# A change to a kernel

A Trainium2 kernel in raw Bass. Each change is traced through the code before it is run; then its result is given, and at the end why.

## The inputs

The reference program's inputs, by name, type and shape:

~~~text
dense_ctx: float32 [512, 16]
ids: int32 [512, 32]
tbl_0: float32 [125000, 32]
tbl_1: float32 [125000, 32]
tbl_2: float32 [1250, 32]
tbl_3: float32 [125000, 32]
tbl_4: float32 [1250, 32]
tbl_5: float32 [1250, 32]
tbl_6: float32 [1000, 32]
tbl_7: float32 [1250, 32]
tbl_8: float32 [1000, 32]
tbl_9: float32 [12500, 32]
tbl_10: float32 [1250, 32]
tbl_11: float32 [125000, 32]
tbl_12: float32 [1000, 32]
tbl_13: float32 [125000, 32]
tbl_14: float32 [125000, 32]
tbl_15: float32 [125000, 32]
tbl_16: float32 [1000, 32]
tbl_17: float32 [1000, 32]
tbl_18: float32 [12500, 32]
tbl_19: float32 [1000, 32]
tbl_20: float32 [1250, 32]
tbl_21: float32 [1000, 32]
tbl_22: float32 [1000, 32]
tbl_23: float32 [1000, 32]
tbl_24: float32 [1000, 32]
tbl_25: float32 [1000, 32]
tbl_26: float32 [1250, 32]
tbl_27: float32 [12500, 32]
tbl_28: float32 [1250, 32]
tbl_29: float32 [1000, 32]
tbl_30: float32 [1000, 32]
tbl_31: float32 [1250, 32]
W_top1: float32 [272, 512]
b_top1: float32 [512]
W_top2: float32 [512, 256]
b_top2: float32 [256]
W_top3: float32 [256, 1]
L0_rec_W0: float32 [1024, 128]
L0_rec_W1: float32 [4096, 128]
~~~

## The kernel

This version passes the check below.

~~~python
from contextlib import ExitStack
import concourse.bass as bass
from concourse import mybir
FP32 = mybir.dt.float32
INT32 = mybir.dt.int32
ALU = mybir.AluOpType
ACT = mybir.ActivationFunctionType
P = 128
B, F, D = 512, 32, 32
J = 128
CTX = 16
N1, N2 = 512, 256
T = B // P
Q = P // D
G = P // Q
HALF = F // 2
F4 = F // 4
BANK = 512
NEAR_PAIRS = 2 * F4 * (F4 - 1)
NEAR = NEAR_PAIRS + HALF
SQ = F4 * F4
FAR = 2 * SQ
PAIRS = NEAR + FAR
CROSS = HALF * HALF
LW = SQ + CROSS + HALF + SQ
WIDE = F + HALF
SIDE = P // 2
QUAD = BANK // P
QPC = 2
GC = QPC * QUAD
X = GC * Q
CT = P // X
NC = T * CT
SLOTS = 2
KEPT = 2 * CT
HPB = BANK // J
NF, NN = HALF // HPB, F // HPB
SQUARED = F4
M1, M2 = N1 // P, N2 // P
def build(nc, dense_ctx, ids, table, starts, w_top1, b_top1, w_top2, b_top2, w_top3, w0, w1, out):
    with ExitStack() as ctx:
        def sbuf(name, shape, dt=FP32):
            return ctx.enter_context(nc.sbuf_tensor(name, shape, dt))
        def sem(name):
            return ctx.enter_context(nc.semaphore(name))
        ids_sb = sbuf("ids_sb", [P, T * G], INT32)
        idx = sbuf("idx", [P, T * G], INT32)
        start_row = sbuf("start_row", [1, Q, F])
        one = sbuf("one", [1, 1])
        rows = sbuf("rows", [P, CT, GC * D])
        stems = sbuf("stems", [P, SLOTS, GC, SIDE])
        blocks = sbuf("blocks", [P, SLOTS, GC, Q, F])
        pairs = sbuf("pairs", [P, SLOTS, GC, PAIRS])
        w1_sb = sbuf("w1_sb", [P, F, J])
        w0_sb = sbuf("w0_sb", [P, F4, J])
        w_near = sbuf("w_near", [P, NEAR])
        w_rest = sbuf("w_rest", [P, LW])
        v_near = sbuf("v_near", [P, F, J])
        v_far = sbuf("v_far", [P, HALF, J])
        v_square = sbuf("v_square", [P, SQUARED, J])
        moved_near = sbuf("moved_near", [P, F, NEAR])
        moved_far = sbuf("moved_far", [P, HALF, P])
        moved_square = sbuf("moved_square", [P, SQUARED, F // SQUARED, F])
        ident = sbuf("ident", [P, P])
        fold = sbuf("fold", [P, X])
        w0_space = sbuf("w0_space", [P, 2 * F * F])
        w0_rows = w0_space[:, 0:F * F].rearrange("p (k j) -> p k j", j=J)
        w0_flat = w0_space[:, F * F:2 * F * F]
        w0_t = w0_flat.rearrange("p (a c) -> p a c", a=F)
        left_space = sbuf("left_space", [P, F * LW])
        left = left_space[:, 0:F * LW]
        near_first = sbuf("near_first", [P, CT * F * X])
        w1_flat = w1_sb[:, :, :].rearrange("p h j -> p (h j)")
        def chunks(flat, start, rows):
            return [flat[:, start + n * rows * X:start + (n + 1) * rows * X].rearrange("p (h x) -> p h x", x=X)
                    for n in range(CT)]
        near_t = chunks(near_first, 0, F) + chunks(left_space, 0, F)
        far_t = chunks(w0_space, 0, HALF) + chunks(left_space, F * P, HALF)
        at = (F + HALF) * P
        field_t = chunks(w1_flat, 0, F4) + chunks(left_space, at, F4)
        square_t = chunks(w1_flat, F4 * P, SQUARED) + chunks(left_space, at + F4 * P, SQUARED)
        at += (F4 + SQUARED) * P
        inter = left_space[:, at:at + 2 * P].rearrange("p (k x) -> p k x", k=2)
        at += 2 * P
        hid1 = left_space[:, at:at + M1 * P].rearrange("p (m x) -> p m x", m=M1)
        at += M1 * P
        hid2 = left_space[:, at:at + M2 * P].rearrange("p (m x) -> p m x", m=M2)
        at += M2 * P
        parts = left_space[:, at:at + 2 * J].rearrange("p (k j) -> p k j", k=2)
        top1 = sbuf("top1", [P, 2, N1])
        top1_ctx = sbuf("top1_ctx", [CTX + 1, N1])
        top2 = sbuf("top2", [P, M1, N2])
        top3 = sbuf("top3", [P, M2])
        bias2 = sbuf("bias2", [P, M2])
        dense = sbuf("dense", [P, T, CTX])
        dense_t = sbuf("dense_t", [CTX + 1, T, P])
        y_row = sbuf("y_row", [1, B])
        psum = ctx.enter_context(nc.psum_tensor("psum", [P, 8, BANK], FP32))
        near_bank = [psum[:, n, :].rearrange("p (x h) -> p h x", h=F) for n in range(QPC)]
        far_bank = psum[:, 2, :].rearrange("p (x h) -> p h x", h=HALF)
        wide_bank = psum[:, 3, :].rearrange("p (x r f) -> p r f x", r=F // F4, f=F4)
        ps_parts = psum[:, 4, 0:2 * J].rearrange("p (k j) -> p k j", k=2)
        ps_x = psum[:, 5, 0:2 * P].rearrange("p (k x) -> p k x", k=2)
        ps_h1 = psum[:, 6, :].rearrange("p (m x) -> p m x", m=M1)
        ps_h2 = psum[:, 6, 0:M2 * P].rearrange("p (m x) -> p m x", m=M2)
        ps_y = psum[0:1, 6, M2 * P:(M2 + 1) * P]
        last_h1 = [psum[:, bank, m * P:(m + 1) * P] for bank in (6, 0) for m in range(M1 // 2)]
        last_h2 = [psum[:, 1 + m, 0:P] for m in range(M2)]
        last_y = psum[0:1, 3, 0:P]
        ps_start = psum[:, 6, 0:1]
        turned = [psum[:, 7, n * GC * F:(n + 1) * GC * F] for n in range(SLOTS)]
        def view(flat, start, *dims):
            return bass.AP(flat.tensor, flat.offset + start, [flat.ap[0], *dims])
        def left_at(h, a, c):
            a, c = min(a, c), max(a, c)
            if a < HALF <= c:
                return h * LW + SQ + a * HALF + c - HALF
            if c < HALF:
                return h * LW + a * F4 + c - F4
            return h * LW + SQ + CROSS + HALF + (a - HALF) * F4 + c - HALF - F4
        def others(quarter):
            half = quarter // 2
            return ((4 * half + 1 - quarter) * F4, F4), ((1 - half) * HALF, HALF)
        def near_row(s, quarter, i):
            return 4 * sum(F4 - r for r in range(1, s)) + quarter * (F4 - s) + i
        ids_loaded = sem("ids_loaded")
        starts_set = sem("starts_set")
        starts_turned = sem("starts_turned")
        idx_ready = sem("idx_ready")
        w0_loaded = [sem(f"w0_loaded{n}") for n in range(2)]
        w1_loaded = [sem(f"w1_loaded{n}") for n in range(4)]
        tower_loaded = sem("tower_loaded")
        ident_cleared = sem("ident_cleared")
        ident_ready = sem("ident_ready")
        fold_ready = sem("fold_ready")
        blocks_cleared = sem("blocks_cleared")
        stems_cleared = sem("stems_cleared")
        gathered = [sem(f"gathered{n}") for n in range(CT)]
        rows_turned = sem("rows_turned")
        stems_ready = sem("stems_ready")
        blocks_ready = sem("blocks_ready")
        products_ready = sem("products_ready")
        w0_turned = sem("w0_turned")
        w0_t_saved = sem("w0_t_saved")
        w0_packed = sem("w0_packed")
        dense_loaded = sem("dense_loaded")
        ones_set = sem("ones_set")
        dense_turned = sem("dense_turned")
        dense_saved = sem("dense_saved")
        w_rest_ready = sem("w_rest_ready")
        w_near_ready = sem("w_near_ready")
        near_cleared = sem("near_cleared")
        square_cleared = sem("square_cleared")
        left_formed = sem("left_formed")
        left_saved = sem("left_saved")
        moved_far_ready = sem("moved_far_ready")
        own_far_added = sem("own_far_added")
        moved_near_ready = sem("moved_near_ready")
        squares_copied = sem("squares_copied")
        moved_square_ready = sem("moved_square_ready")
        v_formed = sem("v_formed")
        v_saved = sem("v_saved")
        v_turned = sem("v_turned")
        v_added = sem("v_added")
        far_formed = sem("far_formed")
        wide_formed = sem("wide_formed")
        near_formed = sem("near_formed")
        near_saved = sem("near_saved")
        far_saved = sem("far_saved")
        fields_saved = sem("fields_saved")
        squares_saved = sem("squares_saved")
        parts_summed = sem("parts_summed")
        parts_saved = sem("parts_saved")
        x_summed = sem("x_summed")
        x_saved = sem("x_saved")
        h1_summed = sem("h1_summed")
        h1_ready = sem("h1_ready")
        h2_summed = sem("h2_summed")
        h2_ready = sem("h2_ready")
        y_summed = sem("y_summed")
        y_saved = sem("y_saved")
        y_stored = sem("y_stored")
        block = ctx.enter_context(nc.Block())
        w0_v = w0.rearrange("(r f c) j -> r c f j", r=Q, f=F4)
        FAR_AT, SQUARE_AT, NEAR_AT = NN, NN + NF, NN + NF + SQUARED // HPB
        STARTS = [start_row[:, :, f] for f in range(F)]
        def v_bank(n):
            return 4 + n % 3
        @block.sync
        def _(sp):
            sp.dma_start(ids_sb[:, :], ids).then_inc(ids_loaded, 16)
            for n in range(2):
                part = slice(n * QUAD, (n + 1) * QUAD)
                sp.dma_start(w0_rows[:, part, :], w0.rearrange("(k p) j -> p k j", p=P)[:, part, :]
                             ).then_inc(w0_loaded[n], 16)
            sp.dma_start(dense[:, :, :], dense_ctx.rearrange("(t p) c -> p t c", p=P)).then_inc(dense_loaded, 16)
            w1_v = w1.rearrange("(h m) j -> m h j", m=J)
            for n in range(4):
                part = slice(n * F4, (n + 1) * F4)
                sp.dma_start(w1_sb[:, part, :], w1_v[:, part, :]).then_inc(w1_loaded[n], 16)
            for r in range(Q):
                sp.dma_start(w0_sb[r * F:(r + 1) * F, :, :], w0_v[r]).then_inc(w0_packed, 16)
            with nc.allow_non_contiguous_dma(reason="a few hundred biases"):
                for dst, src in (
                    (top1[:, :, :], w_top1[0:2 * J, :].rearrange("(k p) n -> p k n", p=P)),
                    (top1_ctx[0:CTX, :], w_top1[2 * J:2 * J + CTX, :]),
                    (top1_ctx[CTX:CTX + 1, :], b_top1.unsqueeze(0)),
                    (top2[:, :, :], w_top2.rearrange("(k p) n -> p k n", p=P)),
                    (top3[:, :], w_top3.rearrange("(k p) n -> p (k n)", p=P)),
                    (bias2[:, :], b_top2.rearrange("(k p) -> p k", p=P)),
                ):
                    sp.dma_start(dst, src).then_inc(tower_loaded, 16)
            sp.wait_ge(y_saved, T)
            sp.dma_start(out.rearrange("b o -> o b"), y_row[:, :]).then_inc(y_stored, 16)
            sp.wait_ge(y_stored, 16)
        @block.gpsimd
        def _(pool):
            for f in range(F // 2, F):
                last = nc.gpsimd.memset(STARTS[f], float(starts[f]))
            last.then_inc(starts_set, 1)
            nc.gpsimd.memset(ident[:, :], 0.0).then_inc(ident_cleared, 1)
            pool.wait_ge(ident_cleared, 1)
            nc.gpsimd.affine_select(out=ident[:, :], in_=ident[:, :], compare_op=ALU.not_equal, fill=1.0,
                                    base=0, pattern=[[-1, P]], channel_multiplier=1).then_inc(ident_ready, 1)
            pool.wait_ge(idx_ready, 1)
            for c in range(NC):
                if c >= CT:
                    pool.wait_ge(rows_turned, c - CT + 1)
                for j in range(GC):
                    g = c * GC + j
                    pool.indirect_dma_start(rows[:, c % CT, j * D:(j + 1) * D], None, table,
                                            bass.IndirectOffsetOnAxis(idx[:, g:g + 1], 0)
                                            ).then_inc(gathered[c % CT], 16)
        @block.vector
        def _(dve):
            nc.vector.memset(one[:, :], 1.0)
            for f in range(F // 2):
                last = nc.vector.memset(STARTS[f], float(starts[f]))
            last.then_inc(starts_set, 1)
            nc.vector.memset(blocks[:, :, :, :, :], 0.0).then_inc(blocks_cleared, 1)
            nc.vector.memset(dense_t[:, :, :], 1.0).then_inc(ones_set, 1)
            dve.wait_ge(starts_turned, 1)
            dve.wait_ge(ids_loaded, 16)
            nc.vector.tensor_scalar(idx[:, :], ids_sb[:, :], ps_start, None, ALU.add).then_inc(idx_ready, 1)
            nc.vector.memset(stems[:, :, :, WIDE:SIDE], 0.0).then_inc(stems_cleared, 1)
            dve.wait_ge(w0_turned, 2)
            nc.vector.tensor_copy(w0_flat[:, BANK:2 * BANK], psum[:, 5, :]).then_inc(w0_t_saved, 1)
            dve.wait_ge(w0_t_saved, 2)
            swapped = w0_t.rearrange("p a c -> p c a")
            for at, first, second in ((0, (0, F4), (F4, HALF)), (SQ, (0, HALF), (HALF, F)),
                                      (LW - SQ, (HALF, HALF + F4), (HALF + F4, F))):
                a, c = slice(*first), slice(*second)
                n = (a.stop - a.start) * (c.stop - c.start)
                nc.vector.tensor_tensor(w_rest[:, at:at + n].rearrange("p (a c) -> p a c", a=a.stop - a.start),
                                        w0_t[:, a, c], swapped[:, a, c], ALU.add)
            nc.vector.tensor_copy(w_rest[:, SQ + CROSS:SQ + CROSS + HALF],
                                  w0_flat[:, HALF * (F + 1):F * F:F + 1]).then_inc(w_rest_ready, 1)
            nc.vector.tensor_copy(w_near[:, NEAR_PAIRS:NEAR], w0_flat[:, 0:HALF * F:F + 1])
            for s in range(1, F4):
                n, start = F4 - s, near_row(s, 0, 0)
                steps = (F4 * (F + 1), 4), (F + 1, n)
                last = nc.vector.tensor_tensor(w_near[:, start:start + 4 * n].rearrange("p (u i) -> p u i", u=4),
                                               view(w0_flat, s, *steps), view(w0_flat, s * F, *steps), ALU.add)
            last.then_inc(w_near_ready, 1)
            near_flat = moved_near[:, :, :].rearrange("p h r -> p (h r)")
            for s in range(1, F4):
                nc.vector.memset(view(near_flat, near_row(s, 0, 0), (F4 * NEAR + F4 - s, 4), (NEAR, F4),
                                      (1, F4 - s)), 0.0)
            last = nc.vector.memset(view(near_flat, NEAR_PAIRS, (F4 * NEAR + F4, 2), (NEAR, F4), (1, F4)), 0.0)
            last.then_inc(near_cleared, 1)
            nc.vector.memset(moved_square[:, :, :, HALF:F], 0.0).then_inc(square_cleared, 1)
            dve.wait_ge(ident_ready, 1)
            nc.vector.tensor_reduce(fold[:, :], ident[:, :].rearrange("p (u x) -> p x u", x=X),
                                    mybir.AxisListType.X, ALU.add).then_inc(fold_ready, 1)
            def left_view(h, a, c, steps):
                here = left_at(h, a, c)
                return view(left, here, *((left_at(h + x, a + y, c + z) - here, n) for (x, y, z), n in steps))
            def form_moved_far(half):
                i, j, c = half * HALF, half * HALF + F4, (1 - half) * HALF
                for n in range(2):
                    dst = moved_far[:, n * F4:(n + 1) * F4, half * SQ:(half + 1) * SQ].rearrange(
                        "p h (i j) -> p h i j", i=F4)
                    last = nc.vector.tensor_tensor(
                        dst,
                        left_view(i, j, c + n * F4, (((0, 0, 1), F4), ((1, 0, 0), F4), ((0, 1, 0), F4))),
                        left_view(j, i, c + n * F4, (((0, 0, 1), F4), ((0, 1, 0), F4), ((1, 0, 0), F4))), ALU.add)
                last.then_inc(moved_far_ready, 1)
            def add_own_far(half):
                dve.wait_ge(moved_far_ready, half + 1)
                i, h = half * HALF, (1 - half) * HALF
                for n in range(2):
                    cols = moved_far[:, n * F4:(n + 1) * F4, half * SQ:(half + 1) * SQ]
                    last = nc.vector.tensor_tensor(
                        cols, cols, left_view(h + n * F4, i, i + F4, (((1, 0, 0), F4), ((0, 0, 1), SQ))), ALU.add)
                last.then_inc(own_far_added, 1)
            def form_moved_near(quarter):
                for s in range(1, F4):
                    n, row = F4 - s, near_row(s, quarter, 0)
                    i, j = quarter * F4, quarter * F4 + s
                    for c, nc_ in others(quarter):
                        last = nc.vector.tensor_tensor(
                            moved_near[:, c:c + nc_, row:row + n],
                            left_view(i, j, c, (((0, 0, 1), nc_), ((1, 1, 0), n) if n > 1 else ((0, 0, 0), 1))),
                            left_view(j, i, c, (((0, 0, 1), nc_), ((1, 1, 0), n) if n > 1 else ((0, 0, 0), 1))),
                            ALU.add)
                return last
            def form_moved_near_squares():
                for quarter in range(2):
                    row, i = NEAR_PAIRS + quarter * F4, quarter * F4
                    for c, n in others(quarter):
                        last = nc.vector.tensor_copy(moved_near[:, c:c + n, row:row + F4],
                                                     left_view(i, i, c, (((0, 0, 1), n), ((1, 1, 0), F4))))
                return last
            def add_own_squares():
                dve.wait_ge(squares_copied, 1)
                for quarter in (2, 3):
                    for h, n in others(quarter):
                        cols = moved_square[:, :, h // SQUARED:(h + n) // SQUARED,
                                            (quarter - 2) * F4:(quarter - 1) * F4].rearrange("p f r i -> p r f i")
                        i = quarter * F4
                        last = nc.vector.tensor_tensor(
                            cols, cols, left_view(i, i, h, (((0, 0, SQUARED), n // SQUARED), ((0, 0, 1), SQUARED),
                                                            ((1, 1, 0), F4))), ALU.add)
                last.then_inc(moved_square_ready, 1)
            def add_moved(k):
                dve.wait_ge(v_saved, k + 1)
                dve.wait_ge(v_turned, k + 1)
                v = v_near[:, k * HPB:(k + 1) * HPB, :].rearrange("p h j -> p (h j)")
                nc.vector.tensor_tensor(v, v, psum[:, v_bank(NEAR_AT + k), :], ALU.add).then_inc(v_added, 1)
            def turn_rows(c):
                dve.wait_ge(gathered[c % CT], (c // CT + 1) * GC * 16)
                if c >= SLOTS:
                    dve.wait_ge(products_ready, c - SLOTS + 1)
                    dve.wait_ge(blocks_ready, c - SLOTS + 1)
                    dve.wait_ge(near_formed, (c - SLOTS + 1) * QPC)
                nc.vector.transpose(stems[:, c % SLOTS, :, 0:F], rows[:, c % CT, :]).then_inc(stems_ready, 1)
                nc.vector.transpose(turned[c % SLOTS], rows[:, c % CT, :]).then_inc(rows_turned, 1)
            def form_products(c):
                dve.wait_ge(rows_turned, c + 1)
                dve.wait_ge(stems_ready, c + 1)
                own = pairs[:, c % SLOTS, :, :]
                by_quarter = turned[c % SLOTS].rearrange("p (g u f) -> p g u f", g=GC, u=4)
                fields = stems[:, c % SLOTS, :, 0:F].rearrange("p g (u f) -> p g u f", u=4)
                for s in range(1, F4):
                    n, start = F4 - s, near_row(s, 0, 0)
                    nc.vector.tensor_tensor(own[:, :, start:start + 4 * n].rearrange("p g (u i) -> p g u i", u=4),
                                            by_quarter[:, :, :, 0:n], fields[:, :, :, s:F4], ALU.mult)
                shape = [P, GC, F4, F4]
                for half in range(2):
                    start = NEAR + half * SQ
                    last = nc.vector.tensor_tensor(
                        own[:, :, start:start + SQ].rearrange("p g (i j) -> p g i j", i=F4),
                        by_quarter[:, :, 2 * half, :].unsqueeze(3).to_broadcast(shape),
                        fields[:, :, 2 * half + 1, :].unsqueeze(2).to_broadcast(shape), ALU.mult)
                last.then_inc(products_ready, 1)
            def save_far(c):
                if c >= KEPT:
                    dve.wait_ge(parts_summed, c - KEPT + 1)
                dve.wait_ge(far_formed, c + 1)
                nc.vector.tensor_copy(far_t[c % KEPT], far_bank).then_inc(far_saved, 1)
                dve.wait_ge(wide_formed, c + 1)
                for side in range(QPC):
                    for k in range(F // F4):
                        last = nc.vector.tensor_copy(
                            field_t[c % KEPT][k * F:(k + 1) * F, :, side * X // 2:(side + 1) * X // 2],
                            wide_bank[side * SIDE:side * SIDE + F, k, :, :])
                last.then_inc(fields_saved, 1)
            turn_rows(0)
            form_products(0)
            dve.wait_ge(near_cleared, 1)
            dve.wait_ge(left_saved, F // 4)
            form_moved_far(0)
            for quarter in range(2):
                form_moved_near(quarter)
            form_moved_near_squares().then_inc(moved_near_ready, 1)
            turn_rows(1)
            form_products(1)
            dve.wait_ge(left_saved, F // 2 * 3 // 4)
            form_moved_near(2)
            dve.wait_ge(left_saved, F // 2)
            form_moved_far(1)
            add_own_far(0)
            add_own_far(1)
            form_moved_near(3).then_inc(moved_near_ready, 1)
            add_own_squares()
            save_far(0)
            turn_rows(2)
            form_products(2)
            save_far(1)
            for k in range(NN):
                add_moved(k)
            for c in range(3, NC):
                save_far(c - 1)
                turn_rows(c)
                form_products(c)
            save_far(NC - 1)
        @block.scalar
        def _(act):
            def form_blocks(c):
                act.wait_ge(stems_ready, c + 1)
                if c >= SLOTS:
                    act.wait_ge(near_formed, (c - SLOTS + 1) * QPC)
                slot = c % SLOTS
                fields = stems[:, slot, :, 0:F]
                nc.scalar.activation(stems[:, slot, :, F:WIDE], fields[:, :, HALF:F], ACT.Square)
                yield
                nc.scalar.activation(pairs[:, slot, :, NEAR_PAIRS:NEAR], fields[:, :, 0:HALF], ACT.Square)
                if c == 0:
                    act.wait_ge(blocks_cleared, 1)
                    act.wait_ge(stems_cleared, 1)
                for q in range(Q):
                    yield
                    own = slice(q * D, (q + 1) * D)
                    last = nc.scalar.copy(blocks[own, slot, :, q, :], fields[own, :, :])
                last.then_inc(blocks_ready, 1)
                yield
            def save_v(n, dst):
                act.wait_ge(v_formed, n + 1)
                nc.scalar.copy(dst.rearrange("p h j -> p (h j)"), psum[:, v_bank(n), :]).then_inc(v_saved, 1)
            def save_near(c):
                if c >= KEPT:
                    act.wait_ge(parts_summed, c - KEPT + 1)
                act.wait_ge(wide_formed, c + 1)
                for side in range(QPC):
                    for k in range(F // F4):
                        last = nc.scalar.copy(
                            square_t[c % KEPT][k * F:(k + 1) * F, :, side * X // 2:(side + 1) * X // 2],
                            wide_bank[side * SIDE + F:(side + 1) * SIDE, k, :, :])
                last.then_inc(squares_saved, 1)
                for quad in range(QPC):
                    act.wait_ge(near_formed, c * QPC + quad + 1)
                    nc.scalar.copy(near_t[c % KEPT][:, :, quad * X // 2:(quad + 1) * X // 2], near_bank[quad]
                                   ).then_inc(near_saved, 1)
            def save_parts(c):
                act.wait_ge(parts_summed, c + 1)
                if c:
                    act.wait_ge(x_summed, c)
                nc.scalar.copy(parts, ps_parts).then_inc(parts_saved, 1)
            def save_x(t):
                act.wait_ge(x_summed, (t + 1) * CT)
                nc.scalar.copy(inter, ps_x).then_inc(x_saved, 1)
            def tower_step(k, t):
                if k == 0:
                    act.wait_ge(h1_summed, t + 1)
                    nc.scalar.activation(hid1, ps_h1, ACT.Relu).then_inc(h1_ready, 1)
                if k == 1:
                    act.wait_ge(h2_summed, t + 1)
                    for m in range(M2):
                        last = nc.scalar.activation(hid2[:, m, :], ps_h2[:, m, :], ACT.Relu,
                                                    bias=bias2[:, m:m + 1])
                    last.then_inc(h2_ready, 1)
                if k == 2:
                    act.wait_ge(y_summed, t + 1)
                    nc.scalar.copy(y_row[:, t * P:(t + 1) * P], ps_y).then_inc(y_saved, 1)
            act.wait_ge(w0_turned, 1)
            nc.scalar.copy(w0_flat[:, 0:BANK], psum[:, 4, :]).then_inc(w0_t_saved, 1)
            act.wait_ge(dense_turned, 1)
            act.wait_ge(ones_set, 1)
            nc.scalar.copy(dense_t[0:CTX, :, :].rearrange("p t x -> p (t x)"), psum[0:CTX, 6, :]
                           ).then_inc(dense_saved, 1)
            pieces = form_blocks(0)
            for k in range(F // 2):
                act.wait_ge(left_formed, k + 1)
                b = 2 * (k % 2)
                nc.scalar.copy(left[:, 2 * k * LW:2 * (k + 1) * LW].rearrange("p (h w) -> p h w", h=2),
                               psum[:, b:b + 2, 0:LW]).then_inc(left_saved, 1)
                if k >= F // 4 - 2:
                    next(pieces, None)
            for _ in pieces:
                pass
            act.wait_ge(left_saved, F // 2)
            act.wait_ge(square_cleared, 1)
            nc.scalar.copy(moved_square[:, :, :, 0:HALF].rearrange("p f r i -> p r f i"),
                           view(left, SQ + CROSS, (SQUARED * LW, F // SQUARED), (LW, SQUARED), (1, HALF))
                           ).then_inc(squares_copied, 1)
            pieces = form_blocks(1)
            for k in range(NN):
                save_v(k, v_near[:, k * HPB:(k + 1) * HPB, :])
                next(pieces, None)
            for _ in pieces:
                pass
            save_near(0)
            for k in range(NF):
                save_v(FAR_AT + k, v_far[:, k * HPB:(k + 1) * HPB, :])
            for _ in form_blocks(2):
                pass
            save_near(1)
            for k in range(SQUARED // HPB):
                save_v(SQUARE_AT + k, v_square[:, k * HPB:(k + 1) * HPB, :])
            act.wait_ge(tower_loaded, 16 * 6)
            for c in range(CT - 1, NC):
                k = c - 3 if c < KEPT else c - 2
                t, step = divmod(c - KEPT + 1, CT)
                save_near(c - 1)
                if c in (KEPT - 1, NC - 1):
                    if c == KEPT - 1:
                        save_x(t)
                    save_parts(k)
                    tower_step(0, t)
                    if c == NC - 1:
                        tower_step(1, t)
                    k += 1
                for _ in form_blocks(c):
                    pass
                if c > KEPT and k % CT == 0:
                    save_x(k // CT - 1)
                save_parts(k)
                if KEPT - 1 < c < NC - 1 and step < 3:
                    tower_step(step, t)
            save_near(NC - 1)
            tower_step(2, T - 2)
            save_parts(NC - 1)
            save_x(T - 1)
            for half in range(2):
                act.wait_ge(h1_summed, T + half)
                m = half * M1 // 2
                nc.scalar.activation(hid1[:, m:m + M1 // 2, :],
                                     psum[:, (6, 0)[half], 0:M1 // 2 * P].rearrange("p (m x) -> p m x", x=P),
                                     ACT.Relu).then_inc(h1_ready, 1)
            for m in range(M2):
                act.wait_ge(h2_summed, T + m)
                nc.scalar.activation(hid2[:, m, :], last_h2[m], ACT.Relu, bias=bias2[:, m:m + 1]
                                     ).then_inc(h2_ready, 1)
            act.wait_ge(y_summed, T)
            nc.scalar.copy(y_row[:, (T - 1) * P:T * P], last_y).then_inc(y_saved, 1)
        @block.tensor
        def _(pe):
            def mm(*args, **kw):
                return nc.tensor.matmul(*args, **kw)
            def form_chunk(c):
                pe.wait_ge(blocks_ready, c + 1)
                pe.wait_ge(products_ready, c + 1)
                slot = c % SLOTS
                if c:
                    pe.wait_ge(far_saved, c)
                for g in range(GC):
                    for half in range(2):
                        other = slice((1 - half) * HALF, (2 - half) * HALF)
                        last = mm(psum[half * SQ:(half + 1) * SQ, 2, g * SQ:(g + 1) * SQ],
                                  pairs[:, slot, g, NEAR + half * SQ:NEAR + (half + 1) * SQ],
                                  blocks[:, slot, g, :, other], start=True, stop=True)
                last.then_inc(far_formed, 1)
                if c:
                    pe.wait_ge(fields_saved, c)
                    pe.wait_ge(squares_saved, c)
                for n in range(QUAD):
                    for side in range(QPC):
                        g = side * QUAD + n
                        last = mm(psum[side * SIDE:(side + 1) * SIDE, 3, n * P:(n + 1) * P], stems[:, slot, g, :],
                                  blocks[:, slot, g, :, :].rearrange("p q h -> p (q h)"), start=True, stop=True)
                last.then_inc(wide_formed, 1)
                for quad in range(QPC):
                    if c:
                        pe.wait_ge(near_saved, (c - 1) * QPC + quad + 1)
                    for n in range(QUAD):
                        g = quad * QUAD + n
                        last = mm(psum[:, quad, n * P:(n + 1) * P], pairs[:, slot, g, 0:NEAR],
                                  blocks[:, slot, g, :, :].rearrange("p q h -> p (q h)"), start=True, stop=True)
                    last.then_inc(near_formed, 1)
            def wait_bank(n):
                if n >= 3:
                    if n - 3 < NEAR_AT:
                        pe.wait_ge(v_saved, n - 2)
                    else:
                        pe.wait_ge(v_added, n - 2 - NEAR_AT)
            def turn(n, columns, done):
                wait_bank(n)
                for i, rows_ in enumerate(columns):
                    last = nc.tensor.transpose(psum[:, v_bank(n), i * J:(i + 1) * J], rows_, ident[:, :])
                last.then_inc(done, 1)
            def sum_chunk(c):
                kept = c % KEPT
                if c:
                    pe.wait_ge(parts_saved, c)
                pe.wait_ge(far_saved, c + 1)
                pe.wait_ge(near_saved, (c + 1) * QPC)
                pe.wait_ge(fields_saved, c + 1)
                pe.wait_ge(squares_saved, c + 1)
                terms = [(1, far_t[kept][:, h, :], v_far[:, h, :]) for h in range(HALF)]
                terms += [(0, field_t[kept][:, f, :], w0_sb[:, f, :]) for f in range(F4)]
                terms += [(1, square_t[kept][:, f, :], v_square[:, f, :]) for f in range(SQUARED)]
                terms += [(1, near_t[kept][:, h, :], v_near[:, h, :]) for h in range(F)]
                for n, (k, sums, v) in enumerate(terms):
                    part = slice(n % Q * X, (n % Q + 1) * X)
                    last = mm(ps_parts[part, k, :], sums, v, start=n < Q, stop=True, skip_group_check=True)
                last.then_inc(parts_summed, 1)
            def add_parts(c):
                t, i = c // CT, c % CT
                pe.wait_ge(parts_saved, c + 1)
                if c == 0:
                    pe.wait_ge(fold_ready, 1)
                if t and i == 0:
                    pe.wait_ge(x_saved, t)
                for k in range(2):
                    last = mm(ps_x[:, k, i * X:(i + 1) * X], parts[:, k, :], fold[:, :], start=True, stop=True)
                last.then_inc(x_summed, 1)
            def tower_step(k, t):
                if k == 0:
                    if t:
                        pe.wait_ge(y_saved, t)
                    for m in range(M1):
                        mm(ps_h1[:, m, :], top1_ctx[:, m * P:(m + 1) * P], dense_t[:, t, :],
                           start=m == 0, stop=False, skip_group_check=True)
                    pe.wait_ge(x_saved, t + 1)
                    for m in range(M1):
                        for i in range(2):
                            last = mm(ps_h1[:, m, :], top1[:, i, m * P:(m + 1) * P], inter[:, i, :],
                                      start=False, stop=i == 1, skip_group_check=True)
                    last.then_inc(h1_summed, 1)
                if k == 1:
                    pe.wait_ge(h1_ready, t + 1)
                    for m in range(M2):
                        for i in range(M1):
                            last = mm(ps_h2[:, m, :], top2[:, i, m * P:(m + 1) * P], hid1[:, i, :],
                                      start=i == 0, stop=i == M1 - 1)
                    last.then_inc(h2_summed, 1)
                if k == 2:
                    pe.wait_ge(h2_ready, t + 1)
                    for i in range(M2):
                        last = mm(ps_y, top3[:, i:i + 1], hid2[:, i, :], start=i == 0, stop=i == M2 - 1)
                    last.then_inc(y_summed, 1)
            pe.wait_ge(starts_set, 2)
            mm(ps_start, start_row[:, :, :].rearrange("p q f -> p (q f)"), one[:, :], start=True, stop=True
               ).then_inc(starts_turned, 1)
            pe.wait_ge(ident_ready, 1)
            for n in range(2):
                pe.wait_ge(w0_loaded[n], 16)
                for k in range(QUAD):
                    last = nc.tensor.transpose(psum[:, 4 + n, k * P:(k + 1) * P], w0_rows[:, n * QUAD + k, :],
                                               ident[:, :])
                last.then_inc(w0_turned, 1)
            pe.wait_ge(dense_loaded, 16)
            pe.wait_ge(idx_ready, 1)
            for t in range(T):
                last = nc.tensor.transpose(psum[0:CTX, 6, t * P:(t + 1) * P], dense[:, t, :], ident[:, :])
            last.then_inc(dense_turned, 1)
            pe.wait_ge(w_rest_ready, 1)
            for k in range(F // 2):
                if 2 * k % F4 == 0:
                    pe.wait_ge(w1_loaded[2 * k // F4], 16)
                if k >= 2:
                    pe.wait_ge(left_saved, k - 1)
                for n in range(2):
                    last = mm(psum[:, 2 * (k % 2) + n, 0:LW], w1_sb[:, 2 * k + n, :],
                              w_rest[:, :], start=True, stop=True)
                last.then_inc(left_formed, 1)
            pe.wait_ge(w_near_ready, 1)
            pe.wait_ge(w0_t_saved, 2)
            pe.wait_ge(dense_saved, 1)
            for k in range(NN):
                wait_bank(k)
                mm(psum[:, v_bank(k), :], w_near[:, :], w1_sb[:, k * HPB:(k + 1) * HPB, :],
                   start=True, stop=True).then_inc(v_formed, 1)
            pe.wait_ge(left_saved, F // 2)
            form_chunk(0)
            pe.wait_ge(own_far_added, 2)
            for k in range(NF):
                turn(FAR_AT + k, [moved_far[:, h, :] for h in range(k * HPB, (k + 1) * HPB)], v_formed)
            form_chunk(1)
            pe.wait_ge(moved_square_ready, 1)
            for k in range(SQUARED // HPB):
                turn(SQUARE_AT + k, [moved_square[:, f, :, :].rearrange("p r i -> p (r i)")
                                     for f in range(k * HPB, (k + 1) * HPB)], v_formed)
            pe.wait_ge(moved_near_ready, 2)
            for k in range(NN):
                turn(NEAR_AT + k, [moved_near[:, h, :] for h in range(k * HPB, (k + 1) * HPB)], v_turned)
            form_chunk(2)
            pe.wait_ge(tower_loaded, 16 * 6)
            pe.wait_ge(w0_packed, 16 * Q)
            pe.wait_ge(v_added, NN)
            pe.wait_ge(v_saved, NEAR_AT)
            for c in range(CT - 1, NC):
                k = c - 3 if c < KEPT else c - 2
                t, step = divmod(c - KEPT + 1, CT)
                if k:
                    add_parts(k - 1)
                sum_chunk(k)
                if c >= KEPT - 1 and step < 3:
                    tower_step(step, t)
                if c in (KEPT - 1, NC - 1):
                    add_parts(k)
                    if c == NC - 1:
                        tower_step(1, t)
                    sum_chunk(k + 1)
                form_chunk(c)
            add_parts(NC - 2)
            tower_step(2, T - 2)
            sum_chunk(NC - 1)
            add_parts(NC - 1)
            pe.wait_ge(y_saved, T - 1)
            for m in range(M1):
                mm(last_h1[m], top1_ctx[:, m * P:(m + 1) * P], dense_t[:, T - 1, :],
                   start=m % (M1 // 2) == 0, stop=False, skip_group_check=True)
            pe.wait_ge(x_saved, T)
            for m in range(M1):
                for i in range(2):
                    last = mm(last_h1[m], top1[:, i, m * P:(m + 1) * P], inter[:, i, :],
                              start=False, stop=i == 1, skip_group_check=True)
                if (m + 1) % (M1 // 2) == 0:
                    last.then_inc(h1_summed, 1)
            for i in range(M1):
                if i % (M1 // 2) == 0:
                    pe.wait_ge(h1_ready, T + i // (M1 // 2))
                for m in range(M2):
                    last = mm(last_h2[m], top2[:, i, m * P:(m + 1) * P], hid1[:, i, :],
                              start=i == 0, stop=i == M1 - 1)
                    if i == M1 - 1:
                        last.then_inc(h2_summed, 1)
            for i in range(M2):
                pe.wait_ge(h2_ready, T + i)
                last = mm(last_y, top3[:, i:i + 1], hid2[:, i, :], start=i == 0, stop=i == M2 - 1)
            last.then_inc(y_summed, 1)
def kernel(**inputs):
    import numpy as np
    import concourse.bacc as bacc
    from concourse.bass_utils import run_bass_kernel_spmd
    nc = bacc.Bacc("TRN2", target_bir_lowering=False, num_devices=1)
    arrays = {}
    def dram(name):
        a = np.ascontiguousarray(inputs[name])
        arrays["in_" + name] = a
        return nc.dram_tensor("in_" + name, a.shape, mybir.dt.from_np(a.dtype), kind="ExternalInput").ap()
    tables = [inputs[f"tbl_{f}"] for f in range(F)]
    starts = [0]
    for table in tables[:-1]:
        starts.append(starts[-1] + table.shape[0])
    ids = inputs["ids"].reshape(T * G, Q, F).transpose(1, 2, 0).reshape(P, T * G)
    inputs = {**inputs, "ids": ids, "rows": np.concatenate(tables, axis=0)}
    args = {name: dram(name) for name in ("dense_ctx", "ids", "rows", "W_top1", "b_top1", "W_top2", "b_top2",
                                          "W_top3", "L0_rec_W0", "L0_rec_W1")}
    out = nc.dram_tensor("out", (B, 1), FP32, kind="ExternalOutput").ap()
    build(nc, args["dense_ctx"], args["ids"], args["rows"], starts, args["W_top1"], args["b_top1"],
          args["W_top2"], args["b_top2"], args["W_top3"], args["L0_rec_W0"], args["L0_rec_W1"], out)
    result = run_bass_kernel_spmd(nc, [arrays], core_ids=[0])
    return result.results[0]["out"]
~~~

## The check

Each version is built for the chip and then run in the instruction-level simulator with its race detector on. The run must end, and the outputs must be finite and agree with the reference within bounds. A version can fail by a data race, a semaphore race, a deadlock, NaN or inf, wrong values, a read of memory that it has not written, or a refusal by the build. The simulator fills memory that was never written with NaN and refuses most reads of bytes that still belong to an earlier tile. The race detector takes semaphore waits and drains, with what follows from them, as order. Queue order serves between TensorE's matmuls and transposes, except in the row-tile case below; on another engine it does not order a compute instruction's write after an earlier compute instruction's read, whatever the distance. It also counts as data races, when nothing orders them, two engines on one PSUM bank and 32-partition quadrant, reads included; two matmuls from different row tiles of one tiling mode into one bank and quadrant; and two Pool instructions in which different Q7 cores both read or both write the same 16 partitions, the cores being counted from each operand's start partition. A wait on an engine's compute instruction covers its earlier compute instructions. Most reads of SBUF or PSUM bytes last written under another tensor's name are refused, padding included.

## Change 1, to the kernel above

~~~diff
--- before.py
+++ after.py
@@ -25,6 +25,7 @@
 LW = SQ + CROSS + HALF + SQ
 WIDE = F + HALF
 SIDE = P // 2
+TWO = Q // 2
 QUAD = BANK // P
 QPC = 2
 GC = QPC * QUAD
@@ -49,7 +50,7 @@
         one = sbuf("one", [1, 1])
         rows = sbuf("rows", [P, CT, GC * D])
         stems = sbuf("stems", [P, SLOTS, GC, SIDE])
-        blocks = sbuf("blocks", [P, SLOTS, GC, Q, F])
+        blocks = sbuf("blocks", [P, SLOTS, GC, TWO, F])
         pairs = sbuf("pairs", [P, SLOTS, GC, PAIRS])
         w1_sb = sbuf("w1_sb", [P, F, J])
         w0_sb = sbuf("w0_sb", [P, F4, J])
@@ -96,9 +97,12 @@
         dense_t = sbuf("dense_t", [CTX + 1, T, P])
         y_row = sbuf("y_row", [1, B])
         psum = ctx.enter_context(nc.psum_tensor("psum", [P, 8, BANK], FP32))
-        near_bank = [psum[:, n, :].rearrange("p (x h) -> p h x", h=F) for n in range(QPC)]
-        far_bank = psum[:, 2, :].rearrange("p (x h) -> p h x", h=HALF)
-        wide_bank = psum[:, 3, :].rearrange("p (x r f) -> p r f x", r=F // F4, f=F4)
+        WIDE_COL = BANK // 2
+        near_bank = [psum[:, n, :].rearrange("p (x h) -> p h x", h=F) for n in range(2)]
+        far_bank = psum[:, 2:4, 0:WIDE_COL].rearrange("p r (x h) -> p h r x", h=HALF)
+        wide_bank = psum[:, 2:4, WIDE_COL:BANK].rearrange("p r (x k f) -> p k f r x", k=F // F4, f=F4)
+        def side_of(sums, side):
+            return sums.rearrange("p f (r s x) -> p s f r x", r=2, s=QPC)[:, side]
         ps_parts = psum[:, 4, 0:2 * J].rearrange("p (k j) -> p k j", k=2)
         ps_x = psum[:, 5, 0:2 * P].rearrange("p (k x) -> p k x", k=2)
         ps_h1 = psum[:, 6, :].rearrange("p (m x) -> p m x", m=M1)
@@ -163,7 +167,6 @@
         v_turned = sem("v_turned")
         v_added = sem("v_added")
         far_formed = sem("far_formed")
-        wide_formed = sem("wide_formed")
         near_formed = sem("near_formed")
         near_saved = sem("near_saved")
         far_saved = sem("far_saved")
@@ -332,7 +335,7 @@
                 if c >= SLOTS:
                     dve.wait_ge(products_ready, c - SLOTS + 1)
                     dve.wait_ge(blocks_ready, c - SLOTS + 1)
-                    dve.wait_ge(near_formed, (c - SLOTS + 1) * QPC)
+                    dve.wait_ge(near_formed, c - SLOTS + 1)
                 nc.vector.transpose(stems[:, c % SLOTS, :, 0:F], rows[:, c % CT, :]).then_inc(stems_ready, 1)
                 nc.vector.transpose(turned[c % SLOTS], rows[:, c % CT, :]).then_inc(rows_turned, 1)
             def form_products(c):
@@ -357,14 +360,15 @@
                 if c >= KEPT:
                     dve.wait_ge(parts_summed, c - KEPT + 1)
                 dve.wait_ge(far_formed, c + 1)
-                nc.vector.tensor_copy(far_t[c % KEPT], far_bank).then_inc(far_saved, 1)
-                dve.wait_ge(wide_formed, c + 1)
                 for side in range(QPC):
+                    fields = side_of(field_t[c % KEPT], side)
                     for k in range(F // F4):
-                        last = nc.vector.tensor_copy(
-                            field_t[c % KEPT][k * F:(k + 1) * F, :, side * X // 2:(side + 1) * X // 2],
-                            wide_bank[side * SIDE:side * SIDE + F, k, :, :])
+                        last = nc.vector.tensor_copy(fields[k * F:(k + 1) * F],
+                                                     wide_bank[side * SIDE:side * SIDE + F, k])
                 last.then_inc(fields_saved, 1)
+                dve.wait_ge(squares_saved, c + 1)
+                nc.vector.tensor_copy(far_t[c % KEPT].rearrange("p h (r x) -> p h r x", r=2), far_bank
+                                      ).then_inc(far_saved, 1)
             turn_rows(0)
             form_products(0)
             dve.wait_ge(near_cleared, 1)
@@ -399,7 +403,7 @@
             def form_blocks(c):
                 act.wait_ge(stems_ready, c + 1)
                 if c >= SLOTS:
-                    act.wait_ge(near_formed, (c - SLOTS + 1) * QPC)
+                    act.wait_ge(near_formed, c - SLOTS + 1)
                 slot = c % SLOTS
                 fields = stems[:, slot, :, 0:F]
                 nc.scalar.activation(stems[:, slot, :, F:WIDE], fields[:, :, HALF:F], ACT.Square)
@@ -411,7 +415,7 @@
                 for q in range(Q):
                     yield
                     own = slice(q * D, (q + 1) * D)
-                    last = nc.scalar.copy(blocks[own, slot, :, q, :], fields[own, :, :])
+                    last = nc.scalar.copy(blocks[own, slot, :, q % TWO, :], fields[own, :, :])
                 last.then_inc(blocks_ready, 1)
                 yield
             def save_v(n, dst):
@@ -420,16 +424,16 @@
             def save_near(c):
                 if c >= KEPT:
                     act.wait_ge(parts_summed, c - KEPT + 1)
-                act.wait_ge(wide_formed, c + 1)
+                act.wait_ge(far_formed, c + 1)
                 for side in range(QPC):
+                    squares = side_of(square_t[c % KEPT], side)
                     for k in range(F // F4):
-                        last = nc.scalar.copy(
-                            square_t[c % KEPT][k * F:(k + 1) * F, :, side * X // 2:(side + 1) * X // 2],
-                            wide_bank[side * SIDE + F:(side + 1) * SIDE, k, :, :])
+                        last = nc.scalar.copy(squares[k * F:(k + 1) * F],
+                                              wide_bank[side * SIDE + F:(side + 1) * SIDE, k])
                 last.then_inc(squares_saved, 1)
-                for quad in range(QPC):
-                    act.wait_ge(near_formed, c * QPC + quad + 1)
-                    nc.scalar.copy(near_t[c % KEPT][:, :, quad * X // 2:(quad + 1) * X // 2], near_bank[quad]
+                act.wait_ge(near_formed, c + 1)
+                for r in range(2):
+                    nc.scalar.copy(near_t[c % KEPT][:, :, r * X // 2:(r + 1) * X // 2], near_bank[r]
                                    ).then_inc(near_saved, 1)
             def save_parts(c):
                 act.wait_ge(parts_summed, c + 1)
@@ -531,32 +535,36 @@
                 pe.wait_ge(blocks_ready, c + 1)
                 pe.wait_ge(products_ready, c + 1)
                 slot = c % SLOTS
-                if c:
-                    pe.wait_ge(far_saved, c)
-                for g in range(GC):
-                    for half in range(2):
-                        other = slice((1 - half) * HALF, (2 - half) * HALF)
-                        last = mm(psum[half * SQ:(half + 1) * SQ, 2, g * SQ:(g + 1) * SQ],
-                                  pairs[:, slot, g, NEAR + half * SQ:NEAR + (half + 1) * SQ],
-                                  blocks[:, slot, g, :, other], start=True, stop=True)
-                last.then_inc(far_formed, 1)
+                halves = [slice(n * SIDE, (n + 1) * SIDE) for n in range(2)]
                 if c:
                     pe.wait_ge(fields_saved, c)
                     pe.wait_ge(squares_saved, c)
+                    pe.wait_ge(far_saved, c)
                 for n in range(QUAD):
-                    for side in range(QPC):
-                        g = side * QUAD + n
-                        last = mm(psum[side * SIDE:(side + 1) * SIDE, 3, n * P:(n + 1) * P], stems[:, slot, g, :],
-                                  blocks[:, slot, g, :, :].rearrange("p q h -> p (q h)"), start=True, stop=True)
-                last.then_inc(wide_formed, 1)
-                for quad in range(QPC):
-                    if c:
-                        pe.wait_ge(near_saved, (c - 1) * QPC + quad + 1)
-                    for n in range(QUAD):
-                        g = quad * QUAD + n
-                        last = mm(psum[:, quad, n * P:(n + 1) * P], pairs[:, slot, g, 0:NEAR],
-                                  blocks[:, slot, g, :, :].rearrange("p q h -> p (q h)"), start=True, stop=True)
-                    last.then_inc(near_formed, 1)
+                    for side, columns in enumerate(halves):
+                        for r, own in enumerate(halves):
+                            g = side * QUAD + n
+                            mm(psum[columns, 2 + r, WIDE_COL + n * SIDE:WIDE_COL + (n + 1) * SIDE],
+                               stems[own, slot, g, :], blocks[own, slot, g, :, :].rearrange("p q h -> p (q h)"),
+                               start=True, stop=True, tile_position=(own.start, columns.start))
+                for g in range(GC):
+                    for half, columns in enumerate(halves):
+                        other = slice((1 - half) * HALF, (2 - half) * HALF)
+                        for r, own in enumerate(halves):
+                            last = mm(psum[columns, 2 + r, g * F:(g + 1) * F],
+                                      pairs[own, slot, g, NEAR + half * SQ:NEAR + (half + 1) * SQ],
+                                      blocks[own, slot, g, :, other], start=True, stop=True,
+                                      tile_position=(own.start, columns.start))
+                last.then_inc(far_formed, 1)
+                if c:
+                    pe.wait_ge(near_saved, c * 2)
+                for g in range(GC):
+                    for columns in halves:
+                        for r, own in enumerate(halves):
+                            last = mm(psum[columns, r, g * SIDE:(g + 1) * SIDE], pairs[own, slot, g, columns],
+                                      blocks[own, slot, g, :, :].rearrange("p q h -> p (q h)"),
+                                      start=True, stop=True, tile_position=(own.start, columns.start))
+                last.then_inc(near_formed, 1)
             def wait_bank(n):
                 if n >= 3:
                     if n - 3 < NEAR_AT:
@@ -573,7 +581,7 @@
                 if c:
                     pe.wait_ge(parts_saved, c)
                 pe.wait_ge(far_saved, c + 1)
-                pe.wait_ge(near_saved, (c + 1) * QPC)
+                pe.wait_ge(near_saved, (c + 1) * 2)
                 pe.wait_ge(fields_saved, c + 1)
                 pe.wait_ge(squares_saved, c + 1)
                 terms = [(1, far_t[kept][:, h, :], v_far[:, h, :]) for h in range(HALF)]
@@ -724,7 +732,7 @@
     starts = [0]
     for table in tables[:-1]:
         starts.append(starts[-1] + table.shape[0])
-    ids = inputs["ids"].reshape(T * G, Q, F).transpose(1, 2, 0).reshape(P, T * G)
+    ids = inputs["ids"].reshape(NC, 2, GC, TWO, F).transpose(1, 3, 4, 0, 2).reshape(P, T * G)
     inputs = {**inputs, "ids": ids, "rows": np.concatenate(tables, axis=0)}
     args = {name: dram(name) for name in ("dense_ctx", "ids", "rows", "W_top1", "b_top1", "W_top2", "b_top2",
                                           "W_top3", "L0_rec_W0", "L0_rec_W1")}
~~~

### Trace

1. The diff, hunk by hunk.
 - `TWO = 2`; `blocks` becomes `[P, 2, 8, 2, 32]`.
 - `far_bank` covers banks 2-3, columns 0:256; `wide_bank` covers banks 2-3, columns 256:512. `near_bank` still covers banks 0 and 1. `side_of` splits the 32 samples of a chunk into (r, s, x).
 - The semaphore `wide_formed` goes.
 - `near_formed` is counted once per chunk in `turn_rows`, `form_blocks` and `save_near`.
 - `save_far` copies fields first, waits `squares_saved`, then copies far.
 - `form_blocks` writes column block `q % TWO`.
 - `save_near` gates squares on `far_formed`.
 - `form_chunk` is rewritten as 64x64 tiles with `tile_position`. `sum_chunk` waits `near_saved` at `(c + 1) * 2`.
 - The host permutes `ids` as (2, TWO, F, NC, GC).

2. Sample numbering. Partition (r, t, f) and column c*8+g hold sample c*32 + r*16 + g*2 + t. The gather uses `idx[:, g:g + 1]` with g = c*GC + j, which is the same column. Since q = 2r+t, partition q*32+f still receives field f, and `start_row` offsets still match. After the 32x32 transposes, partition q*32+d holds dimension d of sample (r, t).

3. Are the block diagonals right? `blocks[own, slot, :, q % TWO, :]` puts q=0 and q=2 in block 0, and q=1 and q=3 in block 1. In row half r = 0, partitions 0-31 fill t=0 and 32-63 fill t=1; the remaining quarters are zero from `memset(blocks[:, :, :, :, :], 0.0)`. That memset covers both slots, and ACT waits `blocks_cleared` at c=0. Contracting 64 partitions therefore yields only each sample's own product.

4. Wide output. For g = side*4+n the output is at partitions side*64.., bank 2+r, column 256 + n*64 + t*32 + h. `wide_bank` reads x = n*2+t (8 values) and h = k*8+f. `side_of` places it at r*16 + side*8 + x, which equals r*16 + g*2 + t. Source and destination shapes are both [32, 8, 2, 8].

5. Far output. `g * F` plus t*16 + h gives 8*32 = 256 columns, ending exactly where wide begins. `far_bank` has x = g*2+t (16 values) and `far_t` splits 32 as (2, 16). The moving operand [64, 2, 16] has 32 columns and the output has 32. Near writes g*64 + t*32 + h, 512 columns of bank r, and goes to `r * X // 2`, that is columns 0:16 or 16:32. The pair columns 0:64 and 64:128 land on the same PSUM partitions. Every column read has been written; stems columns 48:64 are zero from `stems_cleared`.

6. Can two row tiles meet in one bank? Row start 0 writes banks 0 and 2; row start 64 writes banks 1 and 3. Far and wide share bank 2+r but use the same row tile r. Column tiles of one row tile may share a bank on disjoint partitions. No row-tile pair collides. Each matmul is start and stop alone, so clearing bits of the bank harms no sum; the Trainium skill's PSUM page says only bits are cleared, never data.

7. Legality of the new matmuls. K=64 begins at 0 or 64, M=64 is written at 0 or 64, and `tile_position=(own.start, columns.start)` equals both start partitions, the match that the Trainium skill's "TensorE: Matmul & The Clock Gate" asks for. N is 64 or 32. The copies have three free dimensions. A two-bank read by one instruction is allowed; `psum[:, b:b + 2, 0:LW]` is also such a read.

8. Do DVE and ACT meet in banks 2-3? Fields read partitions 0-31 and 64-95 (quadrants 0 and 2). Squares read 32-63 and 96-127 (quadrants 1 and 3). They may overlap in time. The far copy reads all four quadrants, which would clash with the squares; it stands behind `dve.wait_ge(squares_saved, c + 1)`, incremented by ACT's last square copy. ACT then moves to banks 0-1.

9. Does PE overwrite or collide? Chunk c waits `fields_saved`, `squares_saved` and `far_saved` at c before touching banks 2-3, and `near_saved` at 2c before banks 0-1. For c=1 these are 1, 1, 1, 2; for c=15, 15, 15, 15, 30. Two increments per chunk supply them. At c=0 `left_saved` 16 has released all four banks. The readers wait `far_formed`, placed after both wide and far matmuls, so the wait lost with `wide_formed` is covered.

10. Slot reuse. `turn_rows(2)` and `form_blocks(2)` wait `near_formed` 1; for c=15, 14. The increment is on the last near matmul of the chunk and a wait covers earlier PE instructions, so stems, blocks and pairs are free. The second old increment per chunk has no remaining waiter.

11. Does the new DVE wait close a cycle? For `save_far(0)`, ACT reaches `save_near(0)` after `save_v(0..7)` and `form_blocks(1)`; `turn_rows(1)` is earlier on DVE, and `form_chunk(0)` needs nothing from `save_far(0)`. ACT increments `squares_saved` before waiting `near_formed`.

12. `save_far(1)` needs `save_near(1)`, which follows `save_v(8..11)` and `form_blocks(2)`. The former need `own_far_added` 2, which DVE gave before `save_far(0)`; the latter needs `turn_rows(2)`, also earlier on DVE. PE's `form_chunk(1)` needs `far_saved` 1, already given. The last far turn, n=11, waits `v_saved` 9, from ACT after `save_near(0)`, whose `near_formed` 1 exists. The square turns follow chunk 1, and `add_moved` follows `save_far(1)`. No cycle.

13. Main loop. `save_far(c-1)` needs ACT through iteration c-1 and the start of c. At c=9, ACT's earlier `save_parts(6)` needs `sum_chunk(6)`, which needs `far_saved` 7, from `save_far(6)`, done. At c=15, `sum_chunk(14)` needs `far_saved` 15; DVE's `save_far(14)` needs `save_near(14)`, the first act of ACT's iteration 15, fed by PE's `form_chunk(14)`. At the tail, `save_near(15)` precedes everything that waits on `sum_chunk(15)`.

14. Reused SBUF. Writes of `field_t[0]` into `w1_flat` and `far_t[0]` into `w0_space` follow `far_formed` 1, hence all PE uses of w1 and, through `w_near_ready`, DVE's reads of w0. For c=4, `left_space` readers are gone through `own_far_added`, `moved_square_ready` and `moved_near_ready`, which PE waits before chunk 2. Ring reuse at c>=8 keeps `parts_summed`.

15. Tail PSUM. `last_h1` in bank 0, `last_h2` in banks 1-2 and `last_y` in bank 3 follow `sum_chunk(15)`, which waits `far_saved` 16, `near_saved` 32, fields and squares 16. All copies are finished.

16. Weighing. No fault was found. The riskiest new access is the all-quadrant far copy of banks 2-3 beside ACT's square copies, closed by `dve.wait_ge(squares_saved, c + 1)`; next is the row tiling, closed by bank index `2 + r` or `r`. What remains open is how the builder treats the explicit `tile_position`. The forecast is that the version passes.

Verdict before the run: it passes the check (chance of passing: 88 in 100).

### Result

The version passed the check. It also gave the right result on a Trainium2 chip.

## Why change 1 passed

A near version failed with a data race:

~~~text
PsumBankConflict: PSUM bank conflict (core 0): PE WRITE(psum) and the earlier PE WRITE(psum) both use PSUM bank 0, partitions 0-31, and nothing orders them: the earlier instruction is PE instruction #78 and engine PE is only synchronized with PE instructions through #50. PSUM collision: two Tensor Engine matmuls from different row tiles (stationary operands at SBUF partitions 0 and 32, tiling mode 32x128) write the same PSUM bank quadrant (partitions 0-127 and 0-127) without ordering. The PE array runs different row tiles of one tiling mode concurrently; on trn2 this is NRT error 1004 (PSUM_COLLISION) at 4 or more fp32 columns per matmul and silently wrong sums at 1-2 columns.
[cut]
~~~

From that version to this one (the hunks that bear on the fault; 8 others are left out):

~~~diff
--- before.py
+++ after.py
@@ -97,7 +98,10 @@
         y_row = sbuf("y_row", [1, B])
         psum = ctx.enter_context(nc.psum_tensor("psum", [P, 8, BANK], FP32))
-        near_bank = [psum[:, n, :].rearrange("p (x h) -> p h x", h=F) for n in range(QPC)]
-        far_bank = psum[:, 2, :].rearrange("p (x h) -> p h x", h=HALF)
-        wide_bank = psum[:, 3, :].rearrange("p (x r f) -> p r f x", r=F // F4, f=F4)
+        WIDE_COL = BANK // 2
+        near_bank = [psum[:, n, :].rearrange("p (x h) -> p h x", h=F) for n in range(2)]
+        far_bank = psum[:, 2:4, 0:WIDE_COL].rearrange("p r (x h) -> p h r x", h=HALF)
+        wide_bank = psum[:, 2:4, WIDE_COL:BANK].rearrange("p r (x k f) -> p k f r x", k=F // F4, f=F4)
+        def side_of(sums, side):
+            return sums.rearrange("p f (r s x) -> p s f r x", r=2, s=QPC)[:, side]
         ps_parts = psum[:, 4, 0:2 * J].rearrange("p (k j) -> p k j", k=2)
         ps_x = psum[:, 5, 0:2 * P].rearrange("p (k x) -> p k x", k=2)
@@ -358,12 +361,13 @@
                     dve.wait_ge(parts_summed, c - KEPT + 1)
                 dve.wait_ge(far_formed, c + 1)
-                nc.vector.tensor_copy(far_t[c % KEPT], far_bank).then_inc(far_saved, 1)
-                dve.wait_ge(wide_formed, c + 1)
                 for side in range(QPC):
+                    fields = side_of(field_t[c % KEPT], side)
                     for k in range(F // F4):
-                        last = nc.vector.tensor_copy(
-                            field_t[c % KEPT][k * F:(k + 1) * F, :, side * X // 2:(side + 1) * X // 2],
-                            wide_bank[side * SIDE:side * SIDE + F, k, :, :])
+                        last = nc.vector.tensor_copy(fields[k * F:(k + 1) * F],
+                                                     wide_bank[side * SIDE:side * SIDE + F, k])
                 last.then_inc(fields_saved, 1)
+                dve.wait_ge(squares_saved, c + 1)
+                nc.vector.tensor_copy(far_t[c % KEPT].rearrange("p h (r x) -> p h r x", r=2), far_bank
+                                      ).then_inc(far_saved, 1)
             turn_rows(0)
             form_products(0)
@@ -532,32 +536,34 @@
                 pe.wait_ge(products_ready, c + 1)
                 slot = c % SLOTS
-                if c:
-                    pe.wait_ge(far_saved, c)
-                for g in range(GC):
-                    for half in range(2):
-                        other = slice((1 - half) * HALF, (2 - half) * HALF)
-                        last = mm(psum[half * SQ:(half + 1) * SQ, 2, g * SQ:(g + 1) * SQ],
-                                  pairs[:, slot, g, NEAR + half * SQ:NEAR + (half + 1) * SQ],
-                                  blocks[:, slot, g, :, other], start=True, stop=True)
-                last.then_inc(far_formed, 1)
+                halves = [slice(n * SIDE, (n + 1) * SIDE) for n in range(2)]
                 if c:
                     pe.wait_ge(fields_saved, c)
                     pe.wait_ge(squares_saved, c)
+                    pe.wait_ge(far_saved, c)
                 for n in range(QUAD):
-                    for side in range(QPC):
-                        g = side * QUAD + n
-                        last = mm(psum[side * SIDE:(side + 1) * SIDE, 3, n * P:(n + 1) * P], stems[:, slot, g, :],
-                                  blocks[:, slot, g, :, :].rearrange("p q h -> p (q h)"), start=True, stop=True)
-                last.then_inc(wide_formed, 1)
-                for quad in range(QPC):
-                    if c:
-                        pe.wait_ge(near_saved, (c - 1) * QPC + quad + 1)
-                    for n in range(QUAD):
-                        g = quad * QUAD + n
-                        for q in range(Q):
-                            o = slice(q * D, (q + 1) * D)
-                            last = mm(psum[:, quad, n * P + q * F:n * P + (q + 1) * F], pairs[o, slot, g, 0:NEAR],
-                                  stems[o, slot, g, 0:F], start=True, stop=True, tile_position=(q*D, 0))
-                    last.then_inc(near_formed, 1)
+                    for side, columns in enumerate(halves):
+                        for r, own in enumerate(halves):
+                            g = side * QUAD + n
+                            mm(psum[columns, 2 + r, WIDE_COL + n * SIDE:WIDE_COL + (n + 1) * SIDE],
+                               stems[own, slot, g, :], blocks[own, slot, g, :, :].rearrange("p q h -> p (q h)"),
+                               start=True, stop=True, tile_position=(own.start, columns.start))
+                for g in range(GC):
+                    for half, columns in enumerate(halves):
+                        other = slice((1 - half) * HALF, (2 - half) * HALF)
+                        for r, own in enumerate(halves):
+                            last = mm(psum[columns, 2 + r, g * F:(g + 1) * F],
+                                      pairs[own, slot, g, NEAR + half * SQ:NEAR + (half + 1) * SQ],
+                                      blocks[own, slot, g, :, other], start=True, stop=True,
+                                      tile_position=(own.start, columns.start))
+                last.then_inc(far_formed, 1)
+                if c:
+                    pe.wait_ge(near_saved, c * 2)
+                for g in range(GC):
+                    for columns in halves:
+                        for r, own in enumerate(halves):
+                            last = mm(psum[columns, r, g * SIDE:(g + 1) * SIDE], pairs[own, slot, g, columns],
+                                      blocks[own, slot, g, :, :].rearrange("p q h -> p (q h)"),
+                                      start=True, stop=True, tile_position=(own.start, columns.start))
+                last.then_inc(near_formed, 1)
             def wait_bank(n):
                 if n >= 3:
@@ -727,5 +733,5 @@
     for table in tables[:-1]:
         starts.append(starts[-1] + table.shape[0])
-    ids = inputs["ids"].reshape(T * G, Q, F).transpose(1, 2, 0).reshape(P, T * G)
+    ids = inputs["ids"].reshape(NC, 2, GC, TWO, F).transpose(1, 3, 4, 0, 2).reshape(P, T * G)
     inputs = {**inputs, "ids": ids, "rows": np.concatenate(tables, axis=0)}
     args = {name: dram(name) for name in ("dense_ctx", "ids", "rows", "W_top1", "b_top1", "W_top2", "b_top2",
~~~

The easiest place to break was `form_chunk`, which now splits the contraction into two row tiles, `own.start` 0 and 64. The PSUM skill page says different row tiles of one tiling mode must not write one bank and quadrant at the same time, and the checker reports this as a data race when nothing orders them, because queue order does not serve across row tiles of one tiling mode.

The passing version ties the bank to the row tile. Wide and far write `psum[columns, 2 + r, ...]` and near writes `psum[columns, r, ...]`. Row 0 owns banks 0 and 2, and row 64 owns banks 1 and 3. Wide and far share bank 2+r, but from one row tile, in disjoint columns 256:512 and 0:256.

The near version wrote near with `tile_position=(q*D, 0)` into `psum[:, quad, ...]`, so all four q went to one bank. Its message names bank 0, stationary operands at partitions 0 and 32 and mode 32x128, which match q=0 and q=1 with quad=0. Disjoint columns did not help.

On the reading side, the far copy spans all four quadrants of banks 2 and 3, where ACT also reads squares. `dve.wait_ge(squares_saved, c + 1)` orders it. The host's new `ids` permutation keeps sample r*16+g*2+t in the column where its copy puts it.

The trace in hindsight. Step 6 decided it: row start 0 takes banks 0 and 2, row start 64 takes 1 and 3, the separation the near version lacked. Step 8 closed the reader conflict.

Step 7, "The copies have three free dimensions": the near copies have two, h and x; wide and far have three.

Step 9, "Two increments per chunk supply them": only `near_saved` rises by two; `fields_saved`, `squares_saved` and `far_saved` rise by one. The thresholds 15, 15, 15 and 30 are right.

Step 15, "`last_h1` in bank 0": only its second half is there; the first half is in bank 6, which this change does not touch.

The result settles the doubt in step 16 about explicit `tile_position`: the build accepted it, and the chip run was right.

To carry over. When matmuls of one tiling mode are split into row tiles, check for each PSUM bank and quadrant that a single row tile writes it, or that a wait or an explicit drain orders the different ones; disjoint columns in the bank do not separate them.
